# A change to a kernel

A Trainium2 kernel in raw Bass. Each change is traced through the code before it is run; then its result is given, and at the end why.

## The inputs

The reference program's inputs, by name, type and shape:

~~~text
r_dense_x: float32 [2048, 128]
ids: int32 [2048, 26]
tbl_0: float32 [12500, 128]
tbl_1: float32 [1250, 128]
tbl_2: float32 [12500, 128]
tbl_3: float32 [125000, 128]
tbl_4: float32 [12500, 128]
tbl_5: float32 [12500, 128]
tbl_6: float32 [1000, 128]
tbl_7: float32 [12500, 128]
tbl_8: float32 [1000, 128]
tbl_9: float32 [1250, 128]
tbl_10: float32 [12500, 128]
tbl_11: float32 [1000, 128]
tbl_12: float32 [1000, 128]
tbl_13: float32 [1000, 128]
tbl_14: float32 [1000, 128]
tbl_15: float32 [1250, 128]
tbl_16: float32 [1250, 128]
tbl_17: float32 [1250, 128]
tbl_18: float32 [1250, 128]
tbl_19: float32 [1250, 128]
tbl_20: float32 [1250, 128]
tbl_21: float32 [1000, 128]
tbl_22: float32 [1000, 128]
tbl_23: float32 [1250, 128]
tbl_24: float32 [1000, 128]
tbl_25: float32 [1000, 128]
W_top1: float32 [479, 512]
b_top1: float32 [512]
W_top2: float32 [512, 256]
b_top2: float32 [256]
W_top3: float32 [256, 1]
~~~

## The kernel

This version passes the check below.

~~~python
from contextlib import ExitStack
import numpy as np
import concourse.bass as bass
from concourse import mybir
from concourse.alu_op_type import AluOpType as ALU
ACT = mybir.ActivationFunctionType
F32 = mybir.dt.float32
F32R = mybir.dt.float32r
I32 = mybir.dt.int32
P = 128
B = 2048
D = 128
F = 26
TILES = B // P
CT = 2
CHUNKS = TILES // CT
CS = CT * P
Q = 32
QUADS = P // Q
ONE_HOT = [6, 8, 11, 12, 13, 14, 21, 22, 24, 25]
GATHERED = [f for f in range(F) if f not in ONE_HOT]
NO, NG = len(ONE_HOT), len(GATHERED)
ROWS = 1000
KT = 8
assert ROWS <= KT * P
DENSE = 26
ORDER = GATHERED + [DENSE] + ONE_HOT
NF = F + 1
GROUP = 4
GROUPS = [list(range(g, min(g + GROUP, NG))) for g in range(0, NG, GROUP)]
NGR = len(GROUPS)
GS = NF - 1
ROW_BUFS = 3
PK = (NF - 1) // 2
PAIRS = PK * NF
ZT = [(s, min(P, PAIRS - s)) for s in range(0, PAIRS, P)]
NZ = len(ZT)
FULL = sum(n == P for _, n in ZT)
H1, H2 = 512, 256
T1, T2 = H1 // P, H2 // P
MLP_USES = T1 + T2 + 1
RING = 16
UNITS = NO * KT
HALF = NO // 2
assert PAIRS == NF * (NF - 1) // 2 and KT % 2 == 0
LP = NO // 2
LB = 3
PU = 2 * KT
assert NO % 2 == 0 and RING == PU
PARTS = 2
LEAD = (0, 4, 12, 20, 32)
LAST = (CHUNKS - 1) * MLP_USES
def build(nc, t_, out):
    ctx = ExitStack()
    with ctx:
        def sb(name, shape, dt=F32):
            return ctx.enter_context(nc.sbuf_tensor(name, shape, dt))
        def pb(name, shape):
            return ctx.enter_context(nc.psum_tensor(name, shape, F32))
        def sem(name):
            return ctx.enter_context(nc.semaphore(name))
        gather_ids = sb("gather_ids", [P, TILES, NG], I32)
        rows = [sb(f"rows{b}", [P, NG, D]) for b in range(ROW_BUFS)]
        xt = sb("xt", [P, CS, NF])
        dense_x = sb("dense_x", [P, CS])
        ids = [sb(f"ids{h}", [P, HALF, CS], I32) for h in range(2)]
        ids_from = sb("ids_from", [P, NO, CS])
        onehot = sb("onehot", [P, RING, CS], F32R)
        table = sb("table", [P, NO, 2, KT, D], F32R)
        first_i = sb("first_i", [P, 1], I32)
        first = sb("first", [P, 1])
        ident = sb("ident", [P, P])
        lower = sb("lower", [P, PK, PK])
        zs = sb("zs", [P, GS, Q])
        packed = [sb(f"packed{t}", [P, PK, NF]) for t in range(CT)]
        zt = sb("zt", [P, NZ + 1, CS])
        h1 = sb("h1", [P, T1, CS])
        h2 = sb("h2", [P, T2, CS])
        w1 = sb("w1", [P, NZ + 1, H1])
        w2 = sb("w2", [P, T1, H2])
        cols = sb("cols", [P, T1 + T2 + T2])
        y = sb("y", [P, TILES])
        raw = [b[:, a:a + n, :].rearrange("p a s -> p (a s)").rearrange("p (k d) -> p k d", k=KT)
               for b, a, n in ((h1, 0, T1), (zt, 0, NZ + 1), (w1, 0, 2), (w1, 2, 2), (w2, 0, T1))]
        RAWS = len(raw)
        ps_lk = [pb(f"ps_lk{i}", [P, 2, CS]) for i in range(LB)]
        ps_tr = pb("ps_tr", [P, 512])
        ps_gram = pb("ps_gram", [P, Q, Q])
        ps_mlp = pb("ps_mlp", [P, 512])
        ps_zt = pb("ps_zt", [P, 512])
        s_gids = sem("s_gids")
        s_ids = [sem(f"s_ids{h}") for h in range(2)]
        s_from = sem("s_from")
        s_densex = sem("s_densex")
        s_densez = sem("s_densez")
        s_rows = [[sem(f"s_rows{b}_{g}") for g in range(NGR)] for b in range(ROW_BUFS)]
        s_raw = [sem(f"s_raw{j}") for j in range(NO)]
        s_w = sem("s_w")
        s_cols = sem("s_cols")
        s_out = sem("s_out")
        s_ident = sem("s_ident")
        s_const = sem("s_const")
        s_first = sem("s_first")
        s_high = sem("s_high")
        s_low = sem("s_low")
        s_unit = sem("s_unit")
        s_unit_used = sem("s_unit_used")
        s_tr = sem("s_tr")
        s_lk = sem("s_lk")
        s_turned = sem("s_turned")
        s_xdense = sem("s_xdense")
        s_go = sem("s_go")
        s_gpart = sem("s_gpart")
        s_zero = sem("s_zero")
        s_zs = sem("s_zs")
        s_pack1 = sem("s_pack1")
        s_packed = sem("s_packed")
        s_ztps = sem("s_ztps")
        s_zt = sem("s_zt")
        s_mlp = sem("s_mlp")
        s_act = sem("s_act")
        s_carrier = {e: sem(f"s_carrier_{e}") for e in ("dve", "pool", "sp")}
        def bank(c, i):
            return ps_lk[(c * LP + i) % LB]
        def mlp_bank(n):
            return (ps_mlp, ps_zt)[n % 2]
        def last1_bank(t, j):
            return ps_lk[j][:, 0, 0:P] if j < LB else (ps_tr, ps_mlp)[t][:, 0:P]
        def last2_bank(t, j):
            return ((ps_tr, ps_zt)[j][:, 0:P], ps_lk[j][:, 0, 0:P])[t]
        def last3_bank():
            return ps_lk[2][:, 0, :]
        block = ctx.enter_context(nc.Block())
        @block.sync
        def _(sp):
            def load_ids(c, h):
                if c > 0:
                    sp.wait_ge(s_from, (c - 1) * 2 + h + 1)
                    sp.sem_inc(s_carrier["sp"], 1)
                sp.dma_start(ids[h][:, :, :].rearrange("p a s -> p (a s)"),
                             t_["ids_onehot"][c * 2 + h:c * 2 + h + 1, :].to_broadcast([P, HALF * CS])
                             ).then_inc(s_ids[h], 16)
            def load_dense_x(c):
                if c > 0:
                    sp.wait_ge(s_xdense, c)
                    sp.sem_inc(s_carrier["sp"], 1)
                sp.dma_start(dense_x[:, :], t_["dense"][:, c * CS:(c + 1) * CS]).then_inc(s_densex, 16)
            def load_dense_z(c):
                if c > 0:
                    sp.wait_ge(s_mlp, (c - 1) * MLP_USES + T1)
                    sp.sem_inc(s_carrier["sp"], 1)
                sp.dma_start(zt[:, NZ, :], t_["dense"][:, c * CS:(c + 1) * CS]).then_inc(s_densez, 16)
            def load_raw(j):
                if j >= RAWS:
                    sp.wait_ge(s_low, j - RAWS + 1)
                sp.dma_start(raw[j % RAWS][:, :, :], t_[f"tbl_{ONE_HOT[j]}"].rearrange("(p k) d -> p k d", k=KT)
                             ).then_inc(s_raw[j], 16)
            sp.dma_start(gather_ids[:, :, :], t_["ids_gather"].rearrange("p (t f) -> p t f", t=TILES)).then_inc(s_gids, 16)
            load_ids(0, 0)
            for j in range(3):
                load_raw(j)
            load_ids(0, 1)
            for j in range(3, NO):
                load_raw(j)
            load_dense_x(0)
            for h in range(2):
                load_ids(1, h)
            sp.dma_start(cols[:, :], t_["cols"]).then_inc(s_cols, 16)
            sp.wait_ge(s_low, NO)
            load_dense_z(0)
            sp.dma_start(w1[:, 0:FULL, :], t_["w1"][0:FULL * P, :].rearrange("(k p) n -> p k n", p=P)).then_inc(s_w, 16)
            sp.dma_start(w1[0:ZT[-1][1], FULL, :], t_["w1"][FULL * P:PAIRS, :]).then_inc(s_w, 16)
            sp.dma_start(w1[:, NZ, :], t_["w1"][PAIRS:PAIRS + D, :]).then_inc(s_w, 16)
            sp.dma_start(w2[:, :, :], t_["W_top2"].rearrange("(k p) n -> p k n", p=P)).then_inc(s_w, 16)
            load_dense_x(1)
            for c in range(1, CHUNKS):
                if c + 1 < CHUNKS:
                    for h in range(2):
                        load_ids(c + 1, h)
                    load_dense_x(c + 1)
                load_dense_z(c)
            sp.wait_ge(s_act, LAST + CT * (T1 + T2) + 1)
            sp.dma_start(out.rearrange("(p t) o -> p (t o)", t=TILES), y[:, :]).then_inc(s_out, 16)
            sp.wait_ge(s_out, 16)
        @block.gpsimd
        def _(pool):
            def gather(n, g):
                for r in GROUPS[g]:
                    pool.indirect_dma_start(
                        rows[n % ROW_BUFS][:, r, :], None, t_[f"tbl_{GATHERED[r]}"],
                        bass.IndirectOffsetOnAxis(ap=gather_ids[:, n, r:r + 1], axis=0)
                    ).then_inc(s_rows[n % ROW_BUFS][g], 16)
            pool.iota(first_i[:, :], pattern=[[0, 1]], base=0, channel_multiplier=-KT).then_inc(s_const, 1)
            pool.memset(ident[:, :], 0.0).then_inc(s_ident, 1)
            pool.memset(lower[:, :, :], 1.0).then_inc(s_const, 1)
            pool.wait_ge(s_ident, 1)
            pool.affine_select(out=ident[:, :], in_=ident[:, :], compare_op=ALU.not_equal, fill=1.0,
                               base=0, pattern=[[-1, P]], channel_multiplier=1).then_inc(s_ident, 1)
            pool.wait_ge(s_const, 2)
            pool.affine_select(out=lower[:, :, :], in_=lower[:, :, :], compare_op=ALU.is_gt, fill=0.0,
                               base=1, pattern=[[1, PK], [-1, PK]], channel_multiplier=0).then_inc(s_const, 1)
            pool.wait_ge(s_gids, 16)
            for n in range(TILES):
                for h in range(2):
                    b = n * PARTS + h
                    if 0 < b < len(LEAD):
                        pool.wait_ge(s_unit_used, LEAD[b])
                    elif b >= len(LEAD):
                        pool.wait_ge(s_go, max(b - 2 * PARTS, 0) + 1)
                    gather(n, 2 * h)
                    gather(n, 2 * h + 1)
        @block.vector
        def _(dve):
            def make_units(c, lo, hi):
                for u in range(lo, hi):
                    j, k = divmod(u, KT)
                    if u % (HALF * KT) == 0:
                        dve.wait_ge(s_from, c * 2 + (j // HALF + 1))
                    if u % 2 == 0 and c * UNITS + u >= RING:
                        dve.wait_ge(s_unit_used, (c * UNITS + u - RING) // 2 + 1)
                    nc.vector.tensor_scalar(onehot[:, u % RING, :], ids_from[:, j, :],
                                            float(k), None, ALU.is_equal).then_inc(s_unit, 1)
            def pack(c, t):
                dve.wait_ge(s_gpart, (c * CT + t + 1) * PARTS)
                if c * CT + t > 0:
                    dve.wait_ge(s_packed, c * CT + t)
                    dve.sem_inc(s_carrier["dve"], 1)
                nc.vector.transpose(zs[:, :, :], ps_gram[:, :, 0:GS].rearrange("p s g -> p g s")).then_inc(s_zs, 1)
                dve.wait_ge(s_zs, c * CT + t + 1)
                if c > 0:
                    dve.wait_ge(s_ztps, (c - 1) * CT + t + 1)
                nc.vector.tensor_copy(packed[t][:, :, :], zs[:, GS - 1:GS - 1 - PK:-1, NF - 1::-1][:, :, 0:NF]
                                      ).then_inc(s_pack1, 1)
                dve.wait_ge(s_pack1, c * CT + t + 1)
                dve.sem_inc(s_carrier["dve"], 1)
                nc.vector.copy_predicated(packed[t][:, :, 0:PK], lower[:, :, :].bitcast(I32), zs[:, 0:PK, 0:PK]
                                          ).then_inc(s_packed, 1)
            nc.vector.memset(ps_gram[:, :, :], 0.0).then_inc(s_zero, 1)
            dve.wait_ge(s_const, 1)
            nc.vector.tensor_copy(first[:, :], first_i[:, :]).then_inc(s_first, 1)
            for j in range(NO):
                dve.wait_ge(s_high, j + 1)
                nc.vector.tensor_tensor(table[:, j, 1, :, :], raw[j % RAWS][:, :, :],
                                        table[:, j, 0, :, :].bitcast(F32), ALU.subtract).then_inc(s_low, 1)
                make_units(0, j * KT, (j + 1) * KT)
            dve.wait_ge(s_const, 3)
            make_units(1, 0, 2 * PU)
            pack(0, 0)
            make_units(1, 2 * PU, 4 * PU)
            pack(0, 1)
            for c in range(1, CHUNKS - 1):
                make_units(c, 4 * PU, UNITS)
                make_units(c + 1, 0, 2 * PU)
                pack(c, 0)
                make_units(c + 1, 2 * PU, 4 * PU)
                pack(c, 1)
            make_units(CHUNKS - 1, 4 * PU, UNITS)
            for t in range(CT):
                pack(CHUNKS - 1, t)
        @block.scalar
        def _(act):
            def high(j):
                act.wait_ge(s_raw[j], 16)
                nc.scalar.copy(table[:, j, 0, :, :], raw[j % RAWS][:, :, :]).then_inc(s_high, 1)
            def shift_ids(c, h):
                act.wait_ge(s_ids[h], (c + 1) * 16)
                if c > 0:
                    act.wait_ge(s_unit, (c - 1) * UNITS + (h + 1) * (HALF * KT))
                nc.scalar.activation(ids_from[:, h * HALF:(h + 1) * HALF, :], ids[h][:, :, :], ACT.Identity,
                                     bias=first[:, :]).then_inc(s_from, 1)
            def evac_pair(c, i):
                act.wait_ge(s_unit_used, (c * UNITS + (i + 1) * PU) // 2)
                nc.scalar.copy(xt[:, :, NG + 1 + 2 * i:NG + 3 + 2 * i].rearrange("p s f -> p f s"), bank(c, i)[:, :, :]
                               ).then_inc(s_lk, 1)
            def evac_dense(c):
                act.wait_ge(s_densex, (c + 1) * 16)
                nc.scalar.copy(xt[:, :, NG], dense_x[:, :]).then_inc(s_xdense, 1)
            def evac_group(c, t, g):
                act.wait_ge(s_tr, (c * CT + t) * NGR + g + 1)
                n, a = len(GROUPS[g]), GROUPS[g][0]
                nc.scalar.copy(xt[:, t * P:(t + 1) * P, a:a + n].rearrange("p s f -> p f s"),
                               ps_tr[:, 0:n * P].rearrange("p (f s) -> p f s", f=n)).then_inc(s_turned, 1)
            def evac_zt(c, t):
                act.wait_ge(s_ztps, c * CT + t + 1)
                nc.scalar.copy(zt[:, 0:FULL, t * P:(t + 1) * P],
                               ps_zt[:, 0:FULL * P].rearrange("p (k s) -> p k s", k=FULL))
                nc.scalar.copy(zt[0:ZT[-1][1], FULL, t * P:(t + 1) * P],
                               ps_zt[0:ZT[-1][1], FULL * P:(FULL + 1) * P]).then_inc(s_zt, 1)
            def relu1(m, j):
                act.wait_ge(s_mlp, m * MLP_USES + j + 1)
                nc.scalar.activation(h1[:, j, :], mlp_bank(j)[:, 0:CS], ACT.Relu, bias=cols[:, j:j + 1]
                                     ).then_inc(s_act, 1)
            def relu2(m, j):
                act.wait_ge(s_mlp, m * MLP_USES + T1 + j + 1)
                nc.scalar.activation(h2[:, j, :], mlp_bank(T1 + j)[:, 0:CS], ACT.Relu,
                                     bias=cols[:, T1 + j:T1 + j + 1]).then_inc(s_act, 1)
            def keep_y(m):
                act.wait_ge(s_mlp, m * MLP_USES + MLP_USES)
                nc.scalar.copy(y[:, m * CT:(m + 1) * CT], mlp_bank(T1 + T2)[:, 0:CT]).then_inc(s_act, 1)
            def last_relu1(t, j):
                act.wait_ge(s_mlp, LAST + t * T1 + j + 1)
                nc.scalar.activation(h1[:, j, t * P:(t + 1) * P], last1_bank(t, j), ACT.Relu, bias=cols[:, j:j + 1]
                                     ).then_inc(s_act, 1)
            def last_relu2(t, j):
                act.wait_ge(s_mlp, LAST + CT * T1 + t * T2 + j + 1)
                nc.scalar.activation(h2[:, j, t * P:(t + 1) * P], last2_bank(t, j), ACT.Relu,
                                     bias=cols[:, T1 + j:T1 + j + 1]).then_inc(s_act, 1)
            act.wait_ge(s_first, 1)
            shift_ids(0, 0)
            for j in range(3):
                high(j)
            shift_ids(0, 1)
            high(3)
            high(4)
            for i in range(LP):
                evac_pair(0, i)
                evac_group(0, i // NGR, i % NGR)
                if i < LP - 2:
                    high(5 + 2 * i)
                    if 6 + 2 * i < NO:
                        high(6 + 2 * i)
                elif i == LP - 2:
                    shift_ids(1, 0)
                    evac_dense(0)
            evac_group(0, 1, 1)
            shift_ids(1, 1)
            evac_group(0, 1, 2)
            evac_group(0, 1, 3)
            act.wait_ge(s_cols, 16)
            for c in range(1, CHUNKS):
                act.wait_ge(s_gpart, c * CT * PARTS)
                evac_pair(c, 0)
                evac_zt(c - 1, 0)
                evac_group(c, 0, 0 if c == 1 else 3)
                evac_pair(c, 1)
                if c > 1:
                    keep_y(c - 2)
                evac_dense(c)
                evac_zt(c - 1, 1)
                evac_pair(c, 2)
                if c == 1:
                    evac_group(c, 0, 1)
                if c + 1 < CHUNKS:
                    shift_ids(c + 1, 0)
                evac_pair(c, 3)
                evac_pair(c, 4)
                if c == 1:
                    evac_group(c, 0, 2)
                relu1(c - 1, 0)
                if c == 1:
                    evac_group(c, 0, 3)
                evac_group(c, 1, 0)
                relu1(c - 1, 1)
                evac_group(c, 1, 1)
                if c + 1 < CHUNKS:
                    shift_ids(c + 1, 1)
                relu1(c - 1, 2)
                evac_group(c, 1, 2)
                relu1(c - 1, 3)
                evac_group(c, 1, 3)
                relu2(c - 1, 0)
                if c + 1 < CHUNKS:
                    evac_group(c + 1, 0, 0)
                    evac_group(c + 1, 0, 1)
                relu2(c - 1, 1)
                if c + 1 < CHUNKS:
                    evac_group(c + 1, 0, 2)
            c = CHUNKS - 1
            evac_zt(c, 0)
            keep_y(c - 1)
            last_relu1(0, 0)
            last_relu1(0, 1)
            evac_zt(c, 1)
            last_relu1(0, 2)
            last_relu1(0, 3)
            for j in range(T1):
                last_relu1(1, j)
            for t in range(CT):
                for j in range(T2):
                    last_relu2(t, j)
            act.wait_ge(s_mlp, LAST + CT * (T1 + T2) + 1)
            nc.scalar.copy(y[:, c * CT:TILES], last3_bank()[:, 0:CT]).then_inc(s_act, 1)
        @block.tensor
        def _(pe):
            def lookup(c, i):
                if c * LP + i >= LB:
                    pe.wait_ge(s_lk, c * LP + i - LB + 1)
                for j in (2 * i, 2 * i + 1):
                    if c == 0:
                        pe.wait_ge(s_low, j + 1)
                    for k in range(KT):
                        u = j * KT + k
                        if c == 0 and k % 2 == 0:
                            pe.wait_ge(s_unit, u + 2)
                        elif k == 0:
                            pe.wait_ge(s_unit, c * UNITS + u + KT)
                        for part in range(2):
                            m = nc.tensor.matmul(bank(c, i)[:, j % 2, :], table[:, j, part, k, :],
                                                 onehot[:, u % RING, :],
                                                 start=(k == 0 and part == 0), stop=(k == KT - 1 and part == 1))
                        if k % 2 == 1:
                            m.then_inc(s_unit_used, 1)
            def turn(c, t, g):
                n = c * CT + t
                if n * NGR + g > 0:
                    pe.wait_ge(s_turned, n * NGR + g)
                pe.wait_ge(s_rows[n % ROW_BUFS][g], (n // ROW_BUFS + 1) * (16 * len(GROUPS[g])))
                for k, r in enumerate(GROUPS[g]):
                    i = nc.tensor.transpose(ps_tr[:, k * P:(k + 1) * P], rows[n % ROW_BUFS][:, r, :], ident[:, :])
                i.then_inc(s_tr, 1)
            def gram(c, t, part):
                if part == 0:
                    pe.wait_ge(s_lk, (c + 1) * LP)
                    pe.wait_ge(s_turned, (c * CT + t + 1) * NGR)
                    pe.wait_ge(s_xdense, c + 1)
                    if c * CT + t > 0:
                        pe.wait_ge(s_zs, c * CT + t)
                    else:
                        pe.wait_ge(s_zero, 1)
                for s in range(part * (Q // PARTS), (part + 1) * (Q // PARTS)):
                    for q in range(QUADS):
                        x = t * P + q * Q + s
                        i = nc.tensor.matmul(ps_gram[q * Q:q * Q + GS, s, 0:GS], xt[:, x, 0:GS],
                                             xt[:, x, 1:NF], start=True, stop=True)
                        if s == part * (Q // PARTS) + 4 and q == QUADS - 1:
                            i.then_inc(s_go, 1)
                i.then_inc(s_gpart, 1)
            def turn_pairs(c, t):
                pe.wait_ge(s_packed, c * CT + t + 1)
                if t > 0:
                    pe.wait_ge(s_zt, c * CT + t)
                elif c > 0:
                    pe.wait_ge(s_act, (c - 1) * MLP_USES + T1 + T2)
                flat = packed[t][:, :, :].rearrange("p k i -> p (k i)")
                for k, (a, n) in enumerate(ZT):
                    i = nc.tensor.transpose(ps_zt[0:n, k * P:(k + 1) * P], flat[:, a:a + n], ident[:, :])
                i.then_inc(s_ztps, 1)
            def layer1(m, j):
                if j == 0:
                    pe.wait_ge(s_zt, m * CT + CT)
                    pe.wait_ge(s_densez, m * 16 + 16)
                if j >= 2:
                    pe.wait_ge(s_act, m * MLP_USES + j - 1)
                elif j == 0 and m > 0:
                    pe.wait_ge(s_act, m * MLP_USES)
                for k in range(NZ + 1):
                    r = ZT[k][1] if k < NZ else D
                    i = nc.tensor.matmul(mlp_bank(j)[:, 0:CS], w1[0:r, k, j * P:(j + 1) * P], zt[0:r, k, :],
                                         start=(k == 0), stop=(k == NZ))
                i.then_inc(s_mlp, 1)
            def layer2(m, j):
                pe.wait_ge(s_act, m * MLP_USES + T1)
                for k in range(T1):
                    i = nc.tensor.matmul(mlp_bank(T1 + j)[:, 0:CS], w2[:, k, j * P:(j + 1) * P], h1[:, k, :],
                                         start=(k == 0), stop=(k == T1 - 1))
                i.then_inc(s_mlp, 1)
            def layer3(m):
                pe.wait_ge(s_act, m * MLP_USES + T1 + T2)
                for t in range(CT):
                    for k in range(T2):
                        i = nc.tensor.matmul(mlp_bank(T1 + T2)[:, t:t + 1], h2[:, k, t * P:(t + 1) * P],
                                             cols[:, T1 + T2 + k:T1 + T2 + k + 1], start=(k == 0), stop=(k == T2 - 1))
                i.then_inc(s_mlp, 1)
            def last1(t, j):
                if j == 0:
                    pe.wait_ge(s_zt, (CHUNKS - 1) * CT + t + 1)
                    pe.wait_ge(s_densez, CHUNKS * 16)
                if t > 0:
                    pe.wait_ge(s_act, LAST + min(j, LB - 1) + 1)
                for k in range(NZ + 1):
                    r = ZT[k][1] if k < NZ else D
                    i = nc.tensor.matmul(last1_bank(t, j), w1[0:r, k, j * P:(j + 1) * P], zt[0:r, k, t * P:(t + 1) * P],
                                         start=(k == 0), stop=(k == NZ))
                i.then_inc(s_mlp, 1)
            def last2(t, j):
                pe.wait_ge(s_act, LAST + (t + 1) * T1)
                for k in range(T1):
                    i = nc.tensor.matmul(last2_bank(t, j), w2[:, k, j * P:(j + 1) * P], h1[:, k, t * P:(t + 1) * P],
                                         start=(k == 0), stop=(k == T1 - 1))
                i.then_inc(s_mlp, 1)
            def last3():
                for t in range(CT):
                    pe.wait_ge(s_act, LAST + CT * T1 + (t + 1) * T2)
                    for k in range(T2):
                        i = nc.tensor.matmul(last3_bank()[:, t:t + 1], h2[:, k, t * P:(t + 1) * P],
                                             cols[:, T1 + T2 + k:T1 + T2 + k + 1], start=(k == 0), stop=(k == T2 - 1))
                i.then_inc(s_mlp, 1)
            pe.wait_ge(s_ident, 2)
            for i in range(LP):
                lookup(0, i)
                turn(0, i // NGR, i % NGR)
            gram(0, 0, 0)
            lookup(1, 0)
            gram(0, 0, 1)
            turn(0, 1, 1)
            lookup(1, 1)
            turn(0, 1, 2)
            lookup(1, 2)
            turn(0, 1, 3)
            gram(0, 1, 0)
            gram(0, 1, 1)
            for c in range(1, CHUNKS):
                turn_pairs(c - 1, 0)
                if c == 1:
                    turn(c, 0, 0)
                else:
                    turn(c, 0, 3)
                    layer3(c - 2)
                lookup(c, 3)
                turn_pairs(c - 1, 1)
                if c == 1:
                    turn(c, 0, 1)
                lookup(c, 4)
                if c == 1:
                    turn(c, 0, 2)
                    pe.wait_ge(s_cols, 16)
                    pe.wait_ge(s_w, 16 * 4)
                layer1(c - 1, 0)
                if c == 1:
                    turn(c, 0, 3)
                gram(c, 0, 0)
                if c + 1 < CHUNKS:
                    lookup(c + 1, 0)
                turn(c, 1, 0)
                layer1(c - 1, 1)
                turn(c, 1, 1)
                layer1(c - 1, 2)
                gram(c, 0, 1)
                turn(c, 1, 2)
                layer1(c - 1, 3)
                turn(c, 1, 3)
                if c + 1 < CHUNKS:
                    lookup(c + 1, 1)
                layer2(c - 1, 0)
                gram(c, 1, 0)
                if c + 1 < CHUNKS:
                    turn(c + 1, 0, 0)
                    lookup(c + 1, 2)
                    turn(c + 1, 0, 1)
                layer2(c - 1, 1)
                if c + 1 < CHUNKS:
                    turn(c + 1, 0, 2)
                gram(c, 1, 1)
            c = CHUNKS - 1
            turn_pairs(c, 0)
            layer3(c - 1)
            last1(0, 0)
            last1(0, 1)
            turn_pairs(c, 1)
            last1(0, 2)
            last1(0, 3)
            for j in range(T1):
                last1(1, j)
            for t in range(CT):
                for j in range(T2):
                    last2(t, j)
            last3()
def pair_row(a, b):
    f, g = min(a, b), max(a, b)
    return f * NF - f * (f + 1) // 2 + (g - f - 1)
def kernel(**inputs):
    import concourse.bacc as bacc
    from concourse.bass_utils import run_bass_kernel_spmd
    nc = bacc.Bacc("TRN2", target_bir_lowering=False, num_devices=1)
    x = {name: np.ascontiguousarray(a) for name, a in inputs.items()}
    slots = [(i, k) if i < k else (NF - 1 - i, NF - k) for k in range(1, PK + 1) for i in range(NF)]
    perm = [pair_row(ORDER[f], ORDER[g]) for f, g in slots] + list(range(PAIRS, PAIRS + D))
    arrays = {name: x[name] for name in ["W_top2"] + [f"tbl_{f}" for f in GATHERED]}
    for f in ONE_HOT:
        arrays[f"tbl_{f}"] = np.concatenate([x[f"tbl_{f}"], np.zeros((KT * P - ROWS, D), np.float32)])
    arrays["w1"] = x["W_top1"][perm]
    arrays["cols"] = np.ascontiguousarray(np.concatenate(
        [x["b_top1"].reshape(T1, P), x["b_top2"].reshape(T2, P), x["W_top3"].reshape(T2, P)]).T)
    ids = x["ids"].reshape(P, TILES, F)
    arrays["dense"] = np.ascontiguousarray(x["r_dense_x"].reshape(P, TILES, D).transpose(2, 1, 0)).reshape(D, B)
    arrays["ids_gather"] = np.ascontiguousarray(ids[:, :, GATHERED]).reshape(P, TILES * NG)
    arrays["ids_onehot"] = np.ascontiguousarray(
        ids[:, :, ONE_HOT].reshape(P, CHUNKS, CT, NO).transpose(1, 3, 2, 0)).reshape(CHUNKS * 2, HALF * CS)
    t_ = {n: nc.dram_tensor(f"in_{n}", a.shape, mybir.dt.from_np(a.dtype), kind="ExternalInput").ap()
          for n, a in arrays.items()}
    out = nc.dram_tensor("out_y", (B, 1), F32, kind="ExternalOutput").ap()
    build(nc, t_, out)
    r = run_bass_kernel_spmd(nc, [{f"in_{n}": a for n, a in arrays.items()}], core_ids=[0])
    return r.results[0]["out_y"]
~~~

## The check

Each version is built for the chip and then run in the instruction-level simulator with its race detector on. The run must end, and the outputs must be finite and agree with the reference within bounds. A version can fail by a data race, a semaphore race, a deadlock, NaN or inf, wrong values, a read of memory that it has not written, or a refusal by the build. The simulator fills memory that was never written with NaN and refuses most reads of bytes that still belong to an earlier tile.

## Change 1, to the kernel above

~~~diff
--- before.py
+++ after.py
@@ -64,11 +64,10 @@
         xt = sb("xt", [P, CS, NF])
         dense_x = sb("dense_x", [P, CS])
         ids = [sb(f"ids{h}", [P, HALF, CS], I32) for h in range(2)]
-        ids_from = sb("ids_from", [P, NO, CS])
         onehot = sb("onehot", [P, RING, CS], F32R)
         table = sb("table", [P, NO, 2, KT, D], F32R)
-        first_i = sb("first_i", [P, 1], I32)
-        first = sb("first", [P, 1])
+        own_i = sb("own_i", [P, KT], I32)
+        own = sb("own", [P, KT])
         ident = sb("ident", [P, P])
         lower = sb("lower", [P, PK, PK])
         zs = sb("zs", [P, GS, Q])
@@ -90,7 +89,6 @@
         ps_zt = pb("ps_zt", [P, 512])
         s_gids = sem("s_gids")
         s_ids = [sem(f"s_ids{h}") for h in range(2)]
-        s_from = sem("s_from")
         s_densex = sem("s_densex")
         s_densez = sem("s_densez")
         s_rows = [[sem(f"s_rows{b}_{g}") for g in range(NGR)] for b in range(ROW_BUFS)]
@@ -100,7 +98,7 @@
         s_out = sem("s_out")
         s_ident = sem("s_ident")
         s_const = sem("s_const")
-        s_first = sem("s_first")
+        s_own = sem("s_own")
         s_high = sem("s_high")
         s_low = sem("s_low")
         s_unit = sem("s_unit")
@@ -135,7 +133,7 @@
         def _(sp):
             def load_ids(c, h):
                 if c > 0:
-                    sp.wait_ge(s_from, (c - 1) * 2 + h + 1)
+                    sp.wait_ge(s_unit, (c - 1) * UNITS + (h + 1) * (HALF * KT))
                     sp.sem_inc(s_carrier["sp"], 1)
                 sp.dma_start(ids[h][:, :, :].rearrange("p a s -> p (a s)"),
                              t_["ids_onehot"][c * 2 + h:c * 2 + h + 1, :].to_broadcast([P, HALF * CS])
@@ -190,7 +188,7 @@
                         rows[n % ROW_BUFS][:, r, :], None, t_[f"tbl_{GATHERED[r]}"],
                         bass.IndirectOffsetOnAxis(ap=gather_ids[:, n, r:r + 1], axis=0)
                     ).then_inc(s_rows[n % ROW_BUFS][g], 16)
-            pool.iota(first_i[:, :], pattern=[[0, 1]], base=0, channel_multiplier=-KT).then_inc(s_const, 1)
+            pool.iota(own_i[:, :], pattern=[[1, KT]], base=0, channel_multiplier=KT).then_inc(s_const, 1)
             pool.memset(ident[:, :], 0.0).then_inc(s_ident, 1)
             pool.memset(lower[:, :, :], 1.0).then_inc(s_const, 1)
             pool.wait_ge(s_ident, 1)
@@ -215,11 +213,11 @@
                 for u in range(lo, hi):
                     j, k = divmod(u, KT)
                     if u % (HALF * KT) == 0:
-                        dve.wait_ge(s_from, c * 2 + (j // HALF + 1))
+                        dve.wait_ge(s_ids[j // HALF], (c + 1) * 16)
                     if u % 2 == 0 and c * UNITS + u >= RING:
                         dve.wait_ge(s_unit_used, (c * UNITS + u - RING) // 2 + 1)
-                    nc.vector.tensor_scalar(onehot[:, u % RING, :], ids_from[:, j, :],
-                                            float(k), None, ALU.is_equal).then_inc(s_unit, 1)
+                    nc.vector.tensor_scalar(onehot[:, u % RING, :], ids[j // HALF][:, j % HALF, :],
+                                            own[:, k:k + 1], None, ALU.is_equal).then_inc(s_unit, 1)
             def pack(c, t):
                 dve.wait_ge(s_gpart, (c * CT + t + 1) * PARTS)
                 if c * CT + t > 0:
@@ -237,7 +235,9 @@
                                           ).then_inc(s_packed, 1)
             nc.vector.memset(ps_gram[:, :, :], 0.0).then_inc(s_zero, 1)
             dve.wait_ge(s_const, 1)
-            nc.vector.tensor_copy(first[:, :], first_i[:, :]).then_inc(s_first, 1)
+            nc.vector.tensor_copy(own[:, :], own_i[:, :]).then_inc(s_own, 1)
+            dve.wait_ge(s_own, 1)
+            dve.sem_inc(s_carrier["dve"], 1)
             for j in range(NO):
                 dve.wait_ge(s_high, j + 1)
                 nc.vector.tensor_tensor(table[:, j, 1, :, :], raw[j % RAWS][:, :, :],
@@ -262,12 +262,6 @@
             def high(j):
                 act.wait_ge(s_raw[j], 16)
                 nc.scalar.copy(table[:, j, 0, :, :], raw[j % RAWS][:, :, :]).then_inc(s_high, 1)
-            def shift_ids(c, h):
-                act.wait_ge(s_ids[h], (c + 1) * 16)
-                if c > 0:
-                    act.wait_ge(s_unit, (c - 1) * UNITS + (h + 1) * (HALF * KT))
-                nc.scalar.activation(ids_from[:, h * HALF:(h + 1) * HALF, :], ids[h][:, :, :], ACT.Identity,
-                                     bias=first[:, :]).then_inc(s_from, 1)
             def evac_pair(c, i):
                 act.wait_ge(s_unit_used, (c * UNITS + (i + 1) * PU) // 2)
                 nc.scalar.copy(xt[:, :, NG + 1 + 2 * i:NG + 3 + 2 * i].rearrange("p s f -> p f s"), bank(c, i)[:, :, :]
@@ -305,11 +299,8 @@
                 act.wait_ge(s_mlp, LAST + CT * T1 + t * T2 + j + 1)
                 nc.scalar.activation(h2[:, j, t * P:(t + 1) * P], last2_bank(t, j), ACT.Relu,
                                      bias=cols[:, T1 + j:T1 + j + 1]).then_inc(s_act, 1)
-            act.wait_ge(s_first, 1)
-            shift_ids(0, 0)
             for j in range(3):
                 high(j)
-            shift_ids(0, 1)
             high(3)
             high(4)
             for i in range(LP):
@@ -320,10 +311,8 @@
                     if 6 + 2 * i < NO:
                         high(6 + 2 * i)
                 elif i == LP - 2:
-                    shift_ids(1, 0)
                     evac_dense(0)
             evac_group(0, 1, 1)
-            shift_ids(1, 1)
             evac_group(0, 1, 2)
             evac_group(0, 1, 3)
             act.wait_ge(s_cols, 16)
@@ -340,8 +329,6 @@
                 evac_pair(c, 2)
                 if c == 1:
                     evac_group(c, 0, 1)
-                if c + 1 < CHUNKS:
-                    shift_ids(c + 1, 0)
                 evac_pair(c, 3)
                 evac_pair(c, 4)
                 if c == 1:
@@ -352,8 +339,6 @@
                 evac_group(c, 1, 0)
                 relu1(c - 1, 1)
                 evac_group(c, 1, 1)
-                if c + 1 < CHUNKS:
-                    shift_ids(c + 1, 1)
                 relu1(c - 1, 2)
                 evac_group(c, 1, 2)
                 relu1(c - 1, 3)
~~~

### Trace

1. The hunks in order.
 - SBUF: `ids_from` [P, 10, 256] goes. `first_i`/`first` [P, 1] become `own_i`/`own` [P, 8].
 - Semaphores: `s_from` goes and `s_first` becomes `s_own`.
 - SP: `load_ids(c, h)` for c > 0 waits on `s_unit` instead of `s_from`.
 - Pool: the iota writes `own_i`, pattern `[[1, KT]]`, multiplier `KT`.
 - DVE: `make_units` waits on `s_ids[j // HALF]`, reads `ids[j // HALF][:, j % HALF, :]`, and takes the scalar `own[:, k:k + 1]`.
 - DVE start: a copy of `own_i` to `own`, a wait on `s_own`, a carrier increment.
 - ACT: `shift_ids`, its six call sites and the `s_first` wait go.

2. Values. The iota gives own_i[p, k] = 8p + k. The raw table arrives as `rearrange("(p k) d -> p k d", k=KT)`, so partition p and slot k hold row 8p + k. Unit u = (j, k) must be 1 where id == 8p + k. The old form compared id − 8p with k, which is the same predicate. At p = 127, k = 7 the value is 1023, and ids stay below 1000. Head j = 7 has j // HALF = 1, j % HALF = 2. `ids_onehot` rows are c*2 + h with five heads each, so that is the right head.

3. Operands. Is an int32 stream with an fp32 pointer scalar legal for `tensor_scalar`? The Trainium skill, on VectorE, says that the engine computes in fp32, converts integer operands (exact below 2^24), and reads a [P, 1] operand at its own dtype. All ids and all of `own` are far below that. `own[:, k:k + 1]` is [P, 1] at 4-byte alignment, and input and scalar both start at partition 0. The output remains F32R, holding 0 or 1. Space shrinks by 10240 bytes per partition and grows by 56.

4. Who writes `own` before its first read? Pool's iota increments `s_const`; DVE has `dve.wait_ge(s_const, 1)`, then the copy increments `s_own`, then `dve.wait_ge(s_own, 1)`. Same-engine read-after-write on DVE needs a semaphore, and that wait supplies it, ahead of every `tensor_scalar`. Can the second `s_const` increment, from `memset(lower)`, satisfy the wait instead of the iota's? Pool's queue is described as strict FIFO, but the Q7 cores may run ahead individually. For the count to reach 1 without the iota, the memset, later in the stream and over 13*13 elements on every core, would have to complete on all cores first. Each core takes the iota before its part of the memset, so the slowest core has finished the iota by then. Eight elements rather than one do not change this.

5. Read-after-write on `ids`. For u = 0 the DVE waits `s_ids[0]` ≥ 16(c + 1); for u = 40, `s_ids[1]` ≥ 16(c + 1). These are the only two points where a new half is entered, and both are met whatever the splits: ranges 0–32, 32–64, 64–80 contain u = 0 and u = 40 once each. In chunk 7 the threshold is 128, and eight loads per half give 128.

6. Write-after-read on `ids`. `load_ids(c, 0)` waits `s_unit` ≥ (c − 1)*80 + 40, and `load_ids(c, 1)` waits (c − 1)*80 + 80. Chunk c − 1 reads half 0 in units 0..39 and half 1 in units 40..79. The increment is attached to each `tensor_scalar`, and DVE is strict FIFO. For c = 1: 40 and 80; c = 4: 280 and 320; c = 7: 520 and 560. Each equals the last reader exactly.

7. Semaphore race on `s_ids`? Could the DMA of chunk c + 1 help meet the wait for chunk c? It is issued only after units that come behind that wait on the DVE, so the count is already a full multiple of 16. `s_unit` is incremented only by DVE. The carrier increment after SP's wait remains.

8. Deadlock at the start. SP now blocks at `load_ids(1, 1)` until 80 units exist, with `cols`, `load_dense_z(0)` and the weights behind it. Unit 78 waits `s_unit_used` ≥ (78 − 16)//2 + 1 = 32, so `lookup(0, 3)` must finish. That needs `turn(0, 0, 0..2)`, their gathers, and ACT's `evac_pair`, `evac_group`, `high`. All raw loads and `load_dense_x(0)` are issued before `load_ids(1, 0)`, so `evac_dense(0)` is served. Nothing in this path needs `cols` or weights; their first PE use is in c = 1, after `lookup(1, 4)`.

9. Deadlock in a middle trip. SP in iteration c waits for (c + 1)*80 units before `load_dense_x(c + 1)` and `load_dense_z(c)`. Units 64..79 of chunk c need `lookup(c, 3)`. In front of it on PE stand `turn_pairs(c − 1, 0)`, `turn(c, 0, 3)` and `layer3(c − 2)`; ACT needs `evac_pair(c, 0)`. None uses those later loads: `evac_dense(c)` uses `load_dense_x(c)`, and `layer1(c − 1, 0)` uses `load_dense_z(c − 1)`, both issued earlier. In turn, SP's `load_ids(c + 2, 0)` lies behind `load_dense_z(c)`, which wants `layer1(c − 1, 3)`. DVE needs those ids only after `pack(c, 1)`, hence after `gram(c, 1, 1)`, which follows `layer1(c − 1, 3)` on PE. No cycle results. Iteration 7 issues no ids loads.

10. The waits that went with `shift_ids`: `s_ids` (moved to DVE), `s_unit` (moved to SP), `s_first` (only for `first`). Did anything lean on them indirectly? ACT writes of `xt` are covered by PE waits on `s_lk`, `s_turned` and `s_xdense`. Raw buffers reused as `h1`, `zt`, `w1`, `w2` are released by `s_low`, and DVE reached each `s_low` through `s_high`. Weights wait `s_low` ≥ 10. The early ACT writes into `zt` follow `s_ztps`, hence `s_packed`, hence all DVE reads of raw. `onehot` reuse is still guarded by `s_unit_used`.

11. Weighing. No fault appears. The riskiest new access is the reload of `ids[h]` while DVE reads it directly; `sp.wait_ge(s_unit, (c - 1) * UNITS + (h + 1) * (HALF * KT))` closes it at exactly the last reader. Some risk remains in a builder check on the int32 input beside an fp32 scalar. The forecast is a pass.

Verdict before the run: it passes the check (chance of passing: 90 in 100).

### Result

The version passed the check. It also gave the right result on a Trainium2 chip.

## Why change 1 passed

A near version failed with a data race:

~~~text
RaceCondition: Single-core race (core 0)
READ(own) without proper synchronization with prior op WRITE(own) which is DVE instruction #2, but this READ is only synchronized with DVE instructions through #0.
Prior Instruction I-980 : DVE TensorCopy wait:S[s_const]>=1 out=[dt.float32@own_set:[[8, 128], [1, 8]]] in=[dt.int32@own_i_set:[[8, 128], [1, 8]]]  update:S[s_own]++1
[cut]
~~~

From that version to this one:

~~~diff
--- before.py
+++ after.py
@@ -237,4 +237,6 @@
             dve.wait_ge(s_const, 1)
             nc.vector.tensor_copy(own[:, :], own_i[:, :]).then_inc(s_own, 1)
+            dve.wait_ge(s_own, 1)
+            dve.sem_inc(s_carrier["dve"], 1)
             for j in range(NO):
                 dve.wait_ge(s_high, j + 1)
~~~

The change moves the use of the iota constants, which Pool makes, onto the engine that writes their fp32 copy. DVE copies `own_i` to `own`, and every later `tensor_scalar` on DVE reads `own[:, k:k + 1]` as its per-partition scalar. In the earlier kernel `first` was written by DVE and read by ACT, behind `act.wait_ge(s_first, 1)`. Now writer and reader share a queue, and `dve.wait_ge(s_own, 1)` keeps the read behind the copy's completion.

The near version lacks that wait and the carrier increment after it. Its message names READ(own) against the `TensorCopy` that updates `s_own`, with DVE synchronized only through #0. The reader is likely the first `tensor_scalar`. The deciding rule is in both the message and the Trainium skill (VectorE): queue order alone does not make a same-engine read-after-write safe. The skill also says that one intervening DVE op removed the stale read it measured, and here `tensor_tensor` for j = 0 stands between. The near version on a chip is not run, so harm there is unclear. What the carrier increment adds by itself is also not run.

The other exposed place is the reload of `ids[h]`, now read directly by DVE. SP waits for `s_unit` at (c - 1)*80 + 40 or + 80, the completion of that half's last reader.

The trace in hindsight. The forecast was right. Step 4 decided it: it found that `own` is written and read on DVE and closed the hazard with `dve.wait_ge(s_own, 1)`, the wait whose absence accompanies the near version's race. Step 6 closed the `ids` reload; its thresholds 40/80, 280/320 and 520/560 recount correctly, as do the 32 in step 8 and the 128 in step 5. The pass settles the doubt in step 11 about an int32 input beside an fp32 scalar: the build took it, and the chip gave the right result. Steps 8 and 9 on deadlock agree with the run ending. No step rested on left-out lines.

To carry over. When a constant's consumer moves onto the engine that writes it, check for a semaphore wait between the write and the first read on that engine. When a staging copy is removed, check that the reload of its source waits for the last new direct reader.
